# A change to a kernel

A Trainium2 kernel in raw Bass. Each change is traced through the code before it is run; then its result is given, and at the end why.

## The inputs

From the reference program:

~~~python
kernel_name = 'mk_seq_postln_d2_jaxref_r4_e9c903'
~~~

The reference program's inputs, by name, type and shape:

~~~text
L0_attn_x: float32 [8, 512, 256]
L0_attn_Wqkv: float32 [256, 768]
L0_attn_Wproj: float32 [256, 256]
L0_attn_bproj: float32 [256]
L0_attn_alpha: float32 [16]
L0_attn_beta: float32 [16]
L0_attn_gamma: float32 [16]
L0_attn_A: float32 [4, 32, 32]
L0_attn_Wphi1: float32 [4, 32, 16]
L0_attn_bphi1: float32 [4, 16]
L0_attn_Wphi2: float32 [4, 16, 4]
L0_attn_bphi2: float32 [4, 4]
L0_attn_Wpsi1: float32 [4, 32, 32]
L0_attn_bpsi1: float32 [4, 32]
L0_attn_ln_g: float32 [4, 32]
L0_attn_ln_b: float32 [4, 32]
L0_attn_Wpsi2: float32 [4, 32, 4]
L0_attn_bpsi2: float32 [4, 4]
L0_attn_mixing: float32 [4]
L0_attn_temp_scale: float32 []
L0_ffn_slot_query: float32 [1, 16, 256]
L0_ffn_d_Wq: float32 [256, 256]
L0_ffn_d_Wk: float32 [256, 256]
L0_ffn_d_Wv: float32 [256, 256]
L0_ffn_d_Wo: float32 [256, 256]
L0_ffn_d_bq: float32 [256]
L0_ffn_d_bk: float32 [256]
L0_ffn_d_bv: float32 [256]
L0_ffn_d_bo: float32 [256]
L0_ffn_c_Wq: float32 [256, 256]
L0_ffn_c_Wk: float32 [256, 256]
L0_ffn_c_Wv: float32 [256, 256]
L0_ffn_c_Wo: float32 [256, 256]
L0_ffn_c_bq: float32 [256]
L0_ffn_c_bk: float32 [256]
L0_ffn_c_bv: float32 [256]
L0_ffn_c_bo: float32 [256]
L0_ffn_e_ln_g: float32 [16, 256]
L0_ffn_e_ln_b: float32 [16, 256]
L0_ffn_e_W1: float32 [16, 256, 1024]
L0_ffn_e_b1: float32 [16, 1024]
L0_ffn_e_Wg: float32 [16, 256, 1024]
L0_ffn_e_bg: float32 [16, 1024]
L0_ffn_e_W2: float32 [16, 1024, 256]
L0_ffn_e_b2: float32 [16, 256]
L1_attn_Wq: float32 [256, 256]
L1_attn_Wk: float32 [256, 256]
L1_attn_Wv: float32 [256, 256]
L1_attn_Wo: float32 [256, 256]
L1_attn_gn_weight: float32 [256]
L1_attn_gn_bias: float32 [256]
L1_ffn_wqkv: float32 [2, 256, 1536]
L1_ffn_q_scale: float32 [2, 64]
L1_ffn_k_scale: float32 [2, 64]
L1_ffn_wo: float32 [2, 512, 256]
L1_ffn_ln_g: float32 [2, 256]
L1_ffn_ln_b: float32 [2, 256]
L1_ffn_w1: float32 [2, 256, 1364]
L1_ffn_b1: float32 [2, 1364]
L1_ffn_w2: float32 [2, 682, 256]
L1_ffn_b2: float32 [2, 256]
~~~

## The kernel

This version passes the check below. Parts that the changes do not touch are left out, as marked.

~~~python
import concourse.bass as bass
from concourse import mybir
from contextlib import ExitStack
F32 = mybir.dt.float32
BF16 = mybir.dt.bfloat16
ACT = mybir.ActivationFunctionType
ALU = mybir.AluOpType
AX = mybir.AxisListType
P = 128
SEQS, TOKENS, CH = 8, 512, 256
TILES = TOKENS // P
CHUNKS = CH // P
EPS = 1e-5
def split(ap, *sizes):
    names = "abcd"[:len(sizes)]
    return ap.rearrange(f"p ({' '.join(names)}) -> p {' '.join(names)}", **dict(zip(names, sizes)))
# ... lines 17 to 20 left out
def repeated(ap, count):
    return ap.unsqueeze(1).to_broadcast([ap.shape[0], count] + list(ap.shape[1:]))
# ... lines 23 to 25 left out
    def wait_ge(self, sem, value):
        if isinstance(sem, str):
            value += self.continues.get(sem, ("", 0))[1] if value else 0
            sem = self.s[sem]
        if value > self.seen.get(id(sem), 0):
            self.seen[id(sem)] = value
            self.e.wait_ge(sem, value)
# ... lines 33 to 38 left out
class Ring:
    def __init__(self, banks, uses, counts):
        self.banks, self.place, self.uses, self.counts = banks, {u: n for n, u in enumerate(uses)}, uses, counts
    def bank(self, use):
        return self.banks[self.place[use] % len(self.banks)]
    def emptied(self, use):
        n = self.place[use] - len(self.banks)
        if n < 0:
            return None
        kind, unit, index = self.uses[n]
        name, per, first, step = self.counts[kind]
# ... lines 50 to 52 left out
        self.arena, self.at, self.end = arena, at, end
# ... lines 54 to 62 left out
def tasks1():
# ... lines 64 to 69 left out
    for k in range(SEQS):
        if k + 1 < SEQS:
# ... lines 72 to 74 left out
            if k:
                for t, step in enumerate(((4 * k + 1, 0), (4 * k + 1, 2), (4 * k + 1, 3), (4 * k + 3, 1))):
                    at[step].append(("v", k + 1, t))
        if k:
# ... lines 79 to 83 left out
            for t, step in enumerate(((4 * k + 2, 3), (4 * k + 3, 0), (4 * k + 3, 2), (4 * k + 3, 3))):
# ... lines 85 to 90 left out
    for n, step in enumerate(((3, 0), (3, 2), (3, 3))):
# ... lines 92 to 99 left out
class Block1:
    SEMS = ["a_made_p", "a_setup", "a_max", "a_exp", "a_av", "a_shift", "a_qk", "a_v", "a_proj", "a_put0", "a_put1", "a_gate", "a_e", "a_whole", "a_vr",
            "a_rows", "a_xTa", "a_m", "a_prep", "a_out", "a_scale", "a_x", "a_xTd", "a_cutv", "a_cutp", "a_gated", "a_inv", "a_stat", "a_rstd", "a_norm", "a_bias",
            "a_dve", "a_pool", "a_st0", "a_st1", "a_fetch0", "a_fetch1", "a_fetch2", "a_fetch3", "a_shl0", "a_shl1", "a_shl2", "a_shl3", "a_sho0", "a_sho1",
            "a_den_s", "a_den_l", "a_inv_s", "a_inv_l"]
    def layout1(self):
        nc, r = self.nc, Columns(self.arena, self.R, self.END)
        self.w1qkv = split(r.take(1536), CHUNKS, 3, CH)
        self.whole = [r.take(2 * TOKENS) for _ in range(2)]
# ... lines 109 to 117 left out
        assert r.at >= self.R + 11296 + PLACE2 * EARLY2
# ... lines 119 to 139 left out
        self.stacks_dram = nc.dram_tensor("stacks", (2 * SEQS, 2, STACK, HALF * TOKENS), BF16).ap()
        self.shift_dram = nc.dram_tensor("shifts", (UNITS, ROWS * UNIT, TOKENS), BF16).ap()
        self.dens_dram = nc.dram_tensor("dens", (SEQS, 2, UNIT, 4 * TOKENS), F32).ap()
# ... lines 143 to 158 left out
    def bank1(self, use):
        return self.psum[:, (self.misc_early if use in self.misc_early.place else self.misc).bank(use)]
# ... lines 161 to 167 left out
        before = None
# ... lines 169 to 200 left out
        for kind, unit, index in TAIL:
# ... lines 202 to 220 left out
    def tensor1_task(self, e, w, kind, unit, index):
# ... lines 222 to 226 left out
        use = (kind, unit, index)
        bank = self.bank1(use)
        if use in self.misc_early.place:
            emptied = self.misc_early.emptied(use)
        else:
            emptied = self.misc.emptied(use) or ("a_vr", 8)
# ... lines 233 to 265 left out
        elif kind == "turn0" or kind == "turn1":
            c = 1 if kind == "turn1" else 0
            w.wait_ge("a_norm", unit + 1)
            for t in range(TILES):
                i = e.transpose(bank[:, t * P:(t + 1) * P], self.x_nat[:, unit, t, c * P:(c + 1) * P], self.ident)
# ... lines 271 to 297 left out
        s, S = self.s, self.S
# ... lines 299 to 342 left out
        for kind, unit, index in TAIL:
# ... lines 344 to 348 left out
        s, S, bank = self.s, self.S, self.bank1((kind, unit, index)) if kind in MISC else None
# ... lines 350 to 397 left out
        s, S = self.s, self.S
# ... lines 399 to 408 left out
        before = None
# ... lines 410 to 424 left out
        for kind, unit, index in TAIL:
# ... lines 426 to 431 left out
    def vector1_setup(self, e, w):
        s, S, own = self.s, self.S, self.own1
# ... lines 434 to 445 left out
        for g in range(4):
            for n in range(3):
                e.tensor_copy(self.shift16[g][:, :, 2 + n], repeated(beta[:, n, 4 * g:4 * g + 4], TILES)).then_inc(own.up(), 1)
# ... lines 449 to 454 left out
    def vector1_shift(self, e, w, n):
# ... lines 456 to 459 left out
        e.tensor_tensor(mx, mx, repeated(self.S("a_beta")[:, 4 * g:4 * g + 4], TILES), ALU.subtract).then_inc(own.up(), 1)
# ... lines 461 to 468 left out
    def vector1_task(self, e, w, kind, unit, index):
# ... lines 470 to 485 left out
        elif kind == "proj":
            x = self.x_nat[:, unit, index]
# ... lines 488 to 498 left out
        elif kind == "apply":
            w.wait_ge("a_rstd", unit + 1)
            self.normalise(e, self.norm1[unit % 2], self.x_nat[:, unit], s["a_norm"])
# ... lines 502 to 506 left out
        elif kind == "slot" and index == 0:
# ... lines 508 to 512 left out
            for f in range(CHUNKS):
                i = e.tensor_tensor(self.q_blk[:, f], repeated(self.q_T[:, f], 16), spread(head_of[:, f], [P, 16, 16]), ALU.mult)
# ... lines 515 to 520 left out
        whole, left, part = self.whole[n % 2][:, 0:TOKENS], self.whole[n % 2][:, TOKENS:], self.parts[n % 2]
# ... lines 522 to 532 left out
        s, S, own, gated = self.s, self.S, self.own1, self.s["a_gated"]
# ... lines 534 to 587 left out
    def gpsimd1_task(self, e, w, kind, unit, index):
# ... lines 589 to 591 left out
        elif kind == "bias":
# ... lines 593 to 595 left out
            e.tensor_tensor(self.x_nat[:, unit], self.x_nat[:, unit], repeated(self.S("a_bproj"), TILES), ALU.add).then_inc(s["a_bias"], 1)
# ... lines 597 to 616 left out
    def sync1(self, e, w):
# ... lines 618 to 621 left out
        e.dma_start(self.wqk, split(self.dram["a_wqk"], CHUNKS, H1, 2 * HD1)).then_inc(s["l_wqk"], 16)
# ... lines 623 to 626 left out
        e.dma_start(self.pieces["small"], self.dram["small"]).then_inc(s["l_small"], 16)
        self.fetch1(e, w, 2)
        self.fetch1(e, w, 3)
        for u, t in self.steps1():
# ... lines 631 to 639 left out
                    w.wait_ge("a_exp", 16 * (n - 3))
                e.dma_start(split(self.stack[n % 4].bitcast(BF16), 2, UNIT * TOKENS)[STACK:STACK + ROWS, 0],
                            self.shift_dram[n].rearrange("(s j) t -> s (j t)", j=UNIT)).then_inc(s["a_shl%d" % (n % 4)], 16)
            if t == 2 and -1 <= u < SEQS - 1:
                self.load1(e, "n", u + 1)
            if t == 2 and u == 0:
                for k, name in enumerate(("d_Wq", "d_WkT")):
                    e.dma_start(self.slot_w[k], split(self.dram[name], CHUNKS, CH)).then_inc(s["l_slot"], 16)
            if t == 2 and u == 2:
                e.dma_start(self.w1proj, split(self.dram["a_wproj"], 2, CH)).then_inc(s["l_wproj"], 16)
            for task in self.at1[u, t]:
                self.sync1_task(e, w, *task)
    def load1(self, e, kind, *sequences):
        xT = split(self.dram["xT"], SEQS, CHUNKS, TOKENS)
        for b in sequences:
            if kind == "x":
                e.dma_start(self.xT[:, b, :, 1:], xT[:, b]).then_inc(self.s["x%d" % b], 16)
            else:
                e.dma_start(self.x_nat[:, b], self.dram["x"][b].rearrange("(t p) c -> p t c", p=P)).then_inc(self.s["n%d" % b], 16)
    def fetch1(self, e, w, u):
        s, (half, g2) = self.s, divmod(u, 2)
        w.wait_ge("a_st0", 48 * (half + 1))
        w.wait_ge("a_st1", 48 * (half + 1))
        if u >= 4:
            w.wait_ge("a_exp", 16 * (u - 3))
        for side in range(2):
            e.dma_start(split(self.stack[u % 4].bitcast(BF16), 2, UNIT * TOKENS)[0:STACK, side],
                        self.stacks_dram[half, side, :, g2 * UNIT * TOKENS:(g2 + 1) * UNIT * TOKENS]).then_inc(s["a_fetch%d" % (u % 4)], 16)
    def sync1_task(self, e, w, kind, unit, index):
        s = self.s
        if kind != "qk":
            return
        n = 2 * unit + index
        if n < 4:
            w.wait_ge("a_cutv", n + 1)
        else:
            w.wait_ge("a_cutp", n - 3)
        part = self.parts[n % 2]
        to = self.stacks_dram[unit, index].rearrange("(n d) (h t) -> n (d h) t", d=HD1, h=HALF)
        if index == 0:
            runs = ((0, part[:, 0:3]), (3, part[:, 0:2]), (5, part[:, 0:1]))
        else:
            runs = ((0, repeated(part[:, 0], 3)), (3, repeated(part[:, 1], 2)), (5, part[:, 2:3]))
        for at, src in runs:
            e.dma_start(to[at:at + src.shape[1]].rearrange("n q t -> q n t"), src).then_inc(s["a_st%d" % index], 16)
# ... lines 685 to 690 stand in the diff
        ("take", 6, 0), ("s", 7, 0), ("s", 8, 0), ("s", 9, 0)]
FIRST_QUERIES, EXPERT_QUERIES = 3, 14
class Block2:
# ... lines 694 to 700 stand in the diff
        r = Columns(self.arena, self.R, self.R + 11296)
        self.work2 = [r.take(2 * TOKENS + 16) for _ in range(2)]
        self.aT2 = [split(r.take(TILES * 2 * P), TILES, 2, P) for _ in range(2)]
        gathered = r.at
        self.gathered = r.take(CHUNKS * H2 * P)
        wide = r.at
        wv, self.wo_d = r.take(512), [split(r.take(512), 2, CH)]
        self.wv_d = self.arena[:, wide:wide + 512 + HD1]
        self.W2 = {n: split(r.take(512), CHUNKS, CH) for n in ("c_Wq", "c_Wk", "c_Wv", "c_Wo")}
        self.W2["d_Wv"] = split(wv, CHUNKS, CH)
        self.ring2_at = r.at
        r = Columns(self.arena, self.R, gathered)
        self.padded = r.take(CHUNKS * EXPERTS * 32)
        self.first_query = split(r.take(1024), CHUNKS, TOKENS)
        slots = r.take(256 * 4 + 32)
        self.o2, self.h2, self.tmp2 = (slots[:, n * 256:(n + 1) * 256] for n in range(3))
        self.headsT = split(slots[:, 256:768], 4, P)
        self.oT, self.st2 = split(slots[:, 768:1024], CHUNKS, P), slots[:, 1024:]
        self.kvT = split(r.take(512), 2, CHUNKS, P)
        self.chosen = split(r.take(512), EXPERTS, 32)
        r = Columns(self.arena, gathered, wide)
        self.e_bias = [r.take(HIDDEN) for _ in range(2)]
        self.u2, self.g2 = r.take(HIDDEN), r.take(HIDDEN)
        r = Columns(self.arena, gathered, wide)
        self.vblk = [split(r.take(256), CHUNKS, P) for _ in range(SEQS)]
        self.hid2 = Columns(self.arena, wide, wide + HIDDEN).take(HIDDEN)
        r = Columns(self.arena, self.ring2_at, self.ring2_at + RING2 * PLACE2)
        self.ring2 = [r.take(PLACE2) for _ in range(RING2)]
        r = Columns(self.arena, self.R + 22336, r.at)
        assert r.end + 512 <= self.END - 512
        self.wo_d.append(split(self.arena[:, r.end:r.end + 512], 2, CH))
        self.kblk = split(r.take(512), CHUNKS, SEQS, 32)
        self.vo = [split(r.take(512), CHUNKS, CH) for _ in range(3)]
# ... lines 734 to 739 stand in the diff
        s, ps, a, b, c = self.s, self.psum, n, n - 1, n - 2
        if n == 0:
            w.wait_ge("a_m", 512)
            w.wait_ge("s_met", 1)
            w.wait_ge("s_con", 1)
            w.wait_ge("a_e", 4 * TILES * UNITS)
        for t in range(2):
            if a < SEQS:
                w.wait_ge("a_xTa", a + 1)
                w.wait_ge("a_xTd", a + 1)
                if a:
                    w.wait_ge("s_add", 2 * (a - 1) + t + 1)
                for k in range(CHUNKS):
                    i = e.matmul(ps[:, t], self.meet[:, k, t * P:(t + 1) * P], self.xT[:, a, k, 1:], start=k == 0, stop=k == 1)
                i.then_inc(s["s_sc"], 1)
            if 0 <= b < SEQS:
                w.wait_ge("s_norm", 2 * b + t + 1)
                if b:
                    w.wait_ge("s_aT", 2 * (b - 1) + t + 1)
                else:
                    w.wait_ge("a_e", 512)
                for k in range(TILES):
                    i = e.transpose(ps[:, 2 + t, k * P:(k + 1) * P], split(self.work2[b % 2][:, 0:1024], 2, TOKENS)[:, t, k * P:(k + 1) * P], self.ident)
                i.then_inc(s["s_turn"], 1)
        if c >= 0 and ("take", n, 0) not in TAIL:
            self.tensor2_take(e, w, c)
    def tensor2_take(self, e, w, c):
        s, ps = self.s, self.psum
        w.wait_ge("s_aT", 2 * c + 2)
        w.wait_ge("a_out", 32)
        if c >= 2:
            w.wait_ge("s_gath", c - 1)
        for k in range(CHUNKS):
            for t in range(TILES):
                i = e.matmul(ps[:, 4 + c % 2, k * 256:(k + 1) * 256], self.x_nat[:, c, t, k * P:(k + 1) * P], self.aT2[c % 2][:, t].rearrange("p t s -> p (t s)"),
                             start=t == 0, stop=t == TILES - 1)
        i.then_inc(s["s_take"], 1)
    def tensor2_queries(self, e, w, units):
        for unit in units:
            self.tensor2_query_half(e, w, unit, 0)
            self.tensor2_query_half(e, w, unit, 1).then_inc(self.s["q_mm"], 1)
    def tensor2_query_half(self, e, w, unit, c):
        b, f = QUERIES[unit]
        if c == 0:
# ... lines 784 to 786 left out
    def tensor2(self, e, w):
# ... lines 788 to 818 left out
        for q in range(4):
            for which in range(2):
                for n in range(2):
# ... lines 822 to 831 left out
                    i.then_inc(s["x_up"], 1)
# ... lines 833 to 843 left out
            for n in range(2):
# ... lines 845 to 850 left out
                i.then_inc(s["x_down"], 1)
# ... lines 852 to 855 left out
            i.then_inc(s["x_down"], 1)
        w.wait_ge("x_out", 4)
        w.wait_ge("q_x", EXPERT_QUERIES)
        for n, name in enumerate(("c_Wk", "c_Wv")):
# ... lines 860 to 863 left out
        for n in range(SEQS + 4):
            a, c, d = n, n - 2, n - 4
            if 0 <= c < SEQS:
                w.wait_ge("c_mul", c + 1)
                for pair in range(2):
                    bank = self.bank2(w, "pT%d" % pair, c)
                    for t in (2 * pair, 2 * pair + 1):
                        for f in range(CHUNKS):
                            at = (2 * (t % 2) + f) * P
                            i = e.transpose(bank[:, at:at + P], self.s2[c % 3][:, (2 * t + f) * P:(2 * t + f + 1) * P], self.ident)
                    i.then_inc(s["c_turn"], 1)
            if a < SEQS:
                w.wait_ge("c_kb", 1)
                w.wait_ge("q_x", 2 * a + 2)
                w.wait_ge("c_sub", a)
                for t in range(TILES):
                    for f in range(CHUNKS):
                        for r in range(4):
                            rows, at = slice(32 * r, 32 * r + 32), 32 * (2 * t + f)
                            i = e.matmul(ps[:, r, at:at + 32], self.query(a)[rows, f, t * P:(t + 1) * P], self.kblk[rows, f, a], start=True, stop=True)
                i.then_inc(s["c_sc"], 1)
                bank = self.bank2(w, "vo", a)
                w.wait_ge("c_vb", a + 1)
                for f in range(CHUNKS):
                    i = e.matmul(bank[:, f * 256:(f + 1) * 256], self.vblk[a][:, f], W["c_Wo"][:, f], start=True, stop=True)
                i.then_inc(s["c_vo"], 1)
                if a < 2:
                    w.wait_ge("k_kv", 2)
                    self.tensor2_queries(e, w, (EXPERT_QUERIES + a,))
            if 0 <= c < SEQS:
                w.wait_ge("c_aT", 2 * c + 2)
                w.wait_ge("c_cp", c + 1)
                for pair in range(2):
                    if c:
                        w.wait_ge("c_x", 2 * (c - 1) + pair + 1)
                    else:
                        w.wait_ge("q_x", len(QUERIES))
                    for t in range(2):
                        for f in range(CHUNKS):
                            i = e.matmul(ps[:, 6 + pair, t * 256:(t + 1) * 256], self.p2[c % 2][:, 2 * pair + t, f], self.vo[c % 3][:, f], start=f == 0, stop=f == 1)
                    i.then_inc(s["c_av"], 1)
            if 0 <= d < SEQS:
                w.wait_ge("c_norm", d + 1)
                for k in range(CHUNKS):
                    bank = self.bank2(w, "turn%d" % k, d)
                    for t in range(TILES):
                        i = e.transpose(bank[:, t * P:(t + 1) * P], self.x_nat[:, d, t, k * P:(k + 1) * P], self.ident)
                    i.then_inc(s["c_put%d" % k], 1)
# ... lines 912 to 919 stand in the diff
    def bank2(self, w, kind, unit):
        uses = self.uses2
        place = uses.index((kind, unit))
        if place >= 2:
            kind, unit = uses[place - 2]
            w.wait_ge(*{"vo": ("c_cp", unit + 1), "pT0": ("c_aT", 2 * unit + 1), "pT1": ("c_aT", 2 * unit + 2), "turn0": ("c_xT0", unit + 1), "turn1": ("c_xT1", unit + 1)}[kind])
        return self.psum[:, 4 + place % 2]
    @property
    def uses2(self):
        uses = []
        for n in range(SEQS + 4):
            uses += [("pT0", n - 2), ("pT1", n - 2)] * (0 <= n - 2 < SEQS) + [("vo", n)] * (n < SEQS) + [("turn0", n - 4), ("turn1", n - 4)] * (0 <= n - 4)
        return uses
    def scalar2_slot(self, e, w, n):
        s, ps, a, b = self.s, self.psum, n, n - 1
        for t in range(2):
            if a < SEQS:
                work = split(self.work2[a % 2][:, 0:1024], 2, TOKENS)
                st = self.work2[a % 2][:, 1024:]
                w.wait_ge("s_neg", 2 * a + t + 1)
                e.activation(work[:, t], work[:, t], ACT.Exp, bias=st[:, t:t + 1], accum_out=st[:, 4 + t:5 + t]).then_inc(s["s_exp"], 1)
            if 0 <= b < SEQS:
                w.wait_ge("s_turn", 2 * b + t + 1)
                if b >= 2:
                    w.wait_ge("s_take", b - 1)
                e.activation(self.aT2[b % 2][:, :, t], split(ps[:, 2 + t], TILES, P), ACT.Copy).then_inc(s["s_aT"], 1)
    def scalar2_queries(self, e, w, units):
        for unit in units:
            b, f = QUERIES[unit]
            w.wait_ge("q_mm", unit + 1)
            e.activation(self.query(b)[:, f], self.psum[:, 7], ACT.Identity, bias=self.S("c_bq")[:, f:f + 1]).then_inc(self.s["q_x"], 1)
    def scalar2(self, e, w):
        s, ps = self.s, self.psum
        self.scalar2_queries(e, w, range(FIRST_QUERIES))
        hidT = split(self.hid2, 8, P)
        for q in range(4):
            for which, out in enumerate((self.u2, self.g2)):
                if q:
                    w.wait_ge("x_turn", 2 * q)
                for n in range(2):
                    w.wait_ge("x_up", 4 * q + 2 * which + n + 1)
                    e.activation(out[:, n * 512:(n + 1) * 512], ps[:, 2 * which + n], ACT.Silu).then_inc(s["x_act"], 1)
                self.scalar2_queries(e, w, self.queries_in(q, which))
            for n in range(2):
                w.wait_ge("x_turn", 2 * q + n + 1)
                if q:
                    w.wait_ge("x_down", 3 * q)
# ... lines 967 to 970 left out
        for n in range(SEQS + 4):
# ... lines 972 to 983 left out
            if 0 <= f < SEQS:
                w.wait_ge("c_rstd", f + 1)
                small, x = self.norm2[f % 2], self.x_nat[:, f]
# ... lines 987 to 1022 left out
    def vector2_take(self, e, w, n):
        s, ps, a, c = self.s, self.psum, n, n - 2
        if c >= 0:
            g_view = split(self.gathered, CHUNKS, H2, SEQS, SLOTS2)
            w.wait_ge("s_take", c + 1)
# ... lines 1028 to 1039 left out
    def vector2(self, e, w):
        s, S, ps, own = self.s, self.S, self.psum, self.own1
# ... lines 1042 to 1066 left out
        for c in range(CHUNKS):
            bias = repeated(split(S("e_b2T"), CHUNKS, SLOTS2)[:, c], SEQS)
# ... lines 1069 to 1071 left out
        for q in range(4):
# ... lines 1073 to 1076 left out
            w.wait_ge("x_down", 3 * q + 2)
            e.tensor_copy(tmp, ps[:, 6, 0:256]).then_inc(s["x_back"], 1)
            w.wait_ge("x_down", 3 * q + 3)
# ... lines 1080 to 1087 left out
        w.wait_ge("k_kv", 1)
        for f in range(CHUNKS):
            kb = split(self.kvT[:, 0, f], SEQS, SLOTS2).unsqueeze(2).to_broadcast([P, SEQS, 2, SLOTS2])
            i = e.tensor_tensor(split(self.kblk[:, f].rearrange("p b c -> p (b c)"), SEQS, 2, SLOTS2), kb, spread(repeated(S("pair_of"), SEQS), [P, SEQS, 2, SLOTS2]), ALU.mult)
        i.then_inc(s["c_kb"], 1)
        w.wait_ge("k_mm", 2)
        self.vector2_kv(e, 1, "c_bv", 1.0)
        for n in range(SEQS + 2):
            a, b, c = n, n - 1, n - 2
            if 0 <= b < SEQS:
                x, den, rden = self.s2[b % 3][:, 0:1024], self.s2[b % 3][:, 1088:1152], self.s2[b % 3][:, 1152:1216]
                w.wait_ge("c_exp", b + 1)
                e.tensor_reduce(den, split(x, 64, SLOTS2), AX.X, ALU.add).then_inc(own.up(), 1)
                w.wait_ge(own.sem, own.n)
                e.reciprocal(rden, den).then_inc(s["c_rden"], 1)
            if a < SEQS:
                x, mx = self.s2[a % 3][:, 0:1024], self.s2[a % 3][:, 1024:1088]
                scores = ps[:, 0:4, 0:256].rearrange("p r (g s) -> p r g s", s=SLOTS2)
                w.wait_ge("c_sc", a + 1)
                e.tensor_reduce(split(mx, 4, 16), scores, AX.X, ALU.max).then_inc(own.up(), 1)
                w.wait_ge(own.sem, own.n)
                if a >= 3:
                    w.wait_ge("c_turn", 2 * (a - 2))
                e.tensor_tensor(x.rearrange("p (g r s) -> p r g s", r=4, s=SLOTS2), scores, spread(split(mx, 4, 16), [P, 4, 16, SLOTS2]), ALU.subtract).then_inc(s["c_sub"], 1)
            if 0 <= c < SEQS:
                for pair in range(2):
                    y = self.x_nat[:, c, 2 * pair:2 * pair + 2]
                    w.wait_ge("c_av", 2 * c + pair + 1)
                    w.wait_ge("s_bias", c + 1)
                    e.tensor_tensor(y, y, split(ps[:, 6 + pair], 2, 256), ALU.add).then_inc(s["c_x"], 1)
                if c >= 2:
                    w.wait_ge("c_norm", c - 1)
                self.stats_of(e, w, "c_x", [2 * c + 1, 2 * c + 1, 2 * c + 2, 2 * c + 2], self.norm2[c % 2], self.x_nat[:, c], s["c_stat"])
        self.vector3_slot(e, w, 0)
    def vector2_kv(self, e, n, bias, scale):
        for f in range(CHUNKS):
            i = e.tensor_scalar(self.kvT[:, n, f], self.psum[:, 6 + n, f * P:(f + 1) * P], self.S(bias)[:, f:f + 1], scale, ALU.add, ALU.mult)
        i.then_inc(self.s["k_kv"], 1)
    def gpsimd2(self, e, w):
        s, st, own = self.s, self.st2, self.ownp1
        w.wait_ge("s_take", SEQS)
        e.memset(self.padded, 0.0).then_inc(s["h_zero"], 1)
        w.wait_ge("h_p", 1)
        e.tensor_scalar(st[:, 9:10], st[:, 7:8], EPS, None, ALU.add).then_inc(s["h_p"], 1)
        w.wait_ge("h_p", 2)
# ... lines 1133 to 1146 stand in the diff
                mv = split(small[:, 24:32], TILES, 2)
                w.wait_ge("c_stat", c + 1)
                e.tensor_scalar(small[:, 40:44], mv[:, :, 0], -1.0, None, ALU.mult).then_inc(own.up(), 1)
                self.rsqrt(e, w, small, own.sem)
                own.up()
                w.wait_ge(own.sem, own.n)
                e.tensor_tensor(small[:, 44:48], small[:, 40:44], small[:, 32:36], ALU.mult).then_inc(s["c_rstd"], 1)
    def gpsimd2_values(self, e, w, b):
        w.wait_ge("k_kv", 2)
        for f in range(CHUNKS):
            vb = split(self.kvT[:, 1, f], SEQS, SLOTS2)[:, b]
            i = e.tensor_tensor(split(self.vblk[b][:, f], 8, SLOTS2), repeated(vb, 8), spread(self.S("head_at"), [P, 8, SLOTS2]), ALU.mult)
        i.then_inc(self.s["c_vb"], 1)
    def sync2(self, e, w):
        s = self.s
        w.wait_ge("a_av", 4 * UNITS)
# ... lines 1163 to 1168 stand in the diff
        for n in ("c_Wq", "c_Wk", "c_Wv", "c_Wo"):
            e.dma_start(self.W2[n], split(self.dram[n], CHUNKS, CH)).then_inc(s["l_cw"], 16)
        for o in range(EARLY2):
            self.expert2(e, o)
        w.wait_ge("a_xTd", SEQS)
        w.wait_ge("a_xTa", SEQS)
# ... lines 1175 to 1193 stand in the diff
    SEMS = ["l_r", "l_decay"]
    CONTINUES = {
        "r_pq": ("a_qk", 32), "r_nat": ("a_v", 32), "r_kt": ("a_exp", 512), "r_st": ("a_shift", 32), "r_own": ("a_av", 128), "r_y": ("a_max", 512), "r_stat": ("a_gate", 9),
        "r_wo": ("a_proj", 32), "r_put0": ("a_put0", 16), "r_put1": ("a_put1", 16),
        "r_qk": ("a_m", 512), "r_mask": ("a_out", 32), "r_a": ("a_scale", 16), "r_sq": ("a_cutv", 4), "r_mean": ("a_inv", 8),
        "r_var": ("a_setup", 1), "r_yn": ("a_e", 512), "r_coef": ("s_con", 1), "r_x": ("a_x", 32), "r_sn": ("a_stat", 16), "r_norm": ("s_met", 1),
        "r_vn": ("a_vr", 32), "r_kn": ("q_x", 16), "r_xTa": ("a_xTa", 16), "r_xTb": ("a_whole", 40),
        "r_cum": ("a_cutp", 28), "r_rs": ("a_bias", 8), "r_rstd": ("a_rstd", 16)}
    def layout3(self):
        ring = Columns(self.arena, self.ring2_at, self.R + 22336)
        self.wq3, self.wkv3, self.wo3 = split(ring.take(512), CHUNKS, CH), split(ring.take(1024), CHUNKS, 2 * CH), split(ring.take(512), CHUNKS, CH)
        self.decay3 = [split(ring.take(1024), CHUNKS, TOKENS) for _ in range(2)]
        low = Columns(self.arena, self.R, self.R + 8224)
        self.a3 = [split(low.take(4 * TOKENS), 4, TOKENS) for _ in range(2)]
        self.qk3 = [split(r.take(2048), 2, CHUNKS, TOKENS) for r in (low, ring)]
        nat = [r.take(2048) for r in (low, ring)]
        self.kn3, self.vn3 = ([split(n[:, at:at + 1024], TILES, CH) for n in nat] for at in (0, 1024))
        state = Columns(self.arena, self.R + 8224, self.R + 8224 + 768)
        self.state3 = [split(state.take(3 * P), 3, P) for _ in range(2)]
        self.yn3 = [split(ring.take(2 * TOKENS), 2, TOKENS) for _ in range(2)]
        self.st3 = split(ring.take(64), 2, 32)
        self.norm3 = [ring.take(64) for _ in range(2)]
        uses = []
        for n in range(SLOTS3):
            uses += [("q", n, 0), ("q", n, 1), ("k", n, 0), ("k", n, 1), ("nat", n, 0), ("nat", n, 1)] * (n < SEQS)
            uses += [("turn0", n - 3, 0), ("turn1", n - 3, 0)] * (0 <= n - 3 < SEQS - 3)
        self.ring3 = Ring([0, 1], uses, {
            "turn0": ("r_xTb", 1, 1, 1), "turn1": ("r_xTa", 1, 1, 1), "q": ("r_qk", 4, 1, 1), "k": ("r_qk", 4, 3, 1), "nat": ("r_vn", 2, 1, 1)})
    def tensor3(self, e, w):
        for n in range(1, SEQS):
            self.tensor3_slot(e, w, n)
        self.tensor3_last(e, w)
    def tensor3_last(self, e, w):
        b = SEQS - 1
        self.tensor3_own(e, w, b, 0)
        w.wait_ge("r_xTb", SEQS - 3)
        w.wait_ge("r_xTa", SEQS - 3)
        self.tensor4_project(e, w, 0, 0)
        self.tensor3_state(e, w, b, 0)
        self.tensor3_state(e, w, b, 1)
        self.tensor4_project(e, w, 0, 1)
        self.tensor3_y(e, w, b, 0)
        self.tensor3_own(e, w, b, 1)
        self.tensor3_y(e, w, b, 1)
        w.wait_ge("r_a", 8 * SEQS)
# ... lines 1239 to 1382 left out
    def tensor3_turn(self, e, w, b, c):
# ... lines 1384 to 1394 left out
        for t in range(TILES):
            i = e.transpose(bank[:, t * P:(t + 1) * P], self.x_nat[:, b, t, c * P:(c + 1) * P], self.ident)
# ... lines 1397 to 1407 left out
    def scalar3_norm(self, e, w, b):
        small, x = self.norm3[b % 2], self.x_nat[:, b]
# ... lines 1410 to 1459 left out
    def vector3_stats(self, e, w, b):
        self.stats_of(e, w, "r_x", [2 * b + 1, 2 * b + 1, 2 * b + 2, 2 * b + 2], self.norm3[b % 2], self.x_nat[:, b], self.s["r_sn"])
    def vector3_add(self, e, w, b, pair):
        x, bank = self.x_nat[:, b, 2 * pair:2 * pair + 2], 5 if b == SEQS - 1 else 4 + pair
# ... lines 1464 to 1498 left out
    def vector3_state(self, e, w, b, g):
# ... lines 1500 to 1502 left out
        e.tensor_tensor(self.state3[g], split(self.psum[:, 2 + g, 0:3 * P], 3, P), repeated(self.S("same_head32"), 3), ALU.mult).then_inc(self.s["r_mask"], 1)
    def vector3_own(self, e, w, b, g):
# ... lines 1505 to 1507 left out
        for j in range(4):
            e.tensor_tensor(split(self.a3[g][:, j], TILES, P), split(self.psum[:, 2 + j], TILES, P), repeated(self.S("causal"), TILES), ALU.mult).then_inc(self.s["r_a"], 1)
# ... lines 1510 to 1520 left out
        e.tensor_scalar(st[:, :, 8:10], split(self.psum[:, 2, 0:4], 2, 2), 1.0 / HD3, None, ALU.mult).then_inc(self.s["r_mean"], 1)
        w.wait_ge("r_mean", b + 1)
        e.tensor_tensor(st[:, :, 10], st[:, :, 8], st[:, :, 8], ALU.mult).then_inc(own.up(), 1)
        w.wait_ge(own.sem, own.n)
        e.tensor_tensor(st[:, :, 11], st[:, :, 9], st[:, :, 10], ALU.subtract).then_inc(self.s["r_var"], 1)
    def vector3_coefficients(self, e, w, b):
        own, st, S = self.own1, self.st3, self.S
        w.wait_ge("r_rs", b + 1)
        if b:
            w.wait_ge("r_yn", 2 * b)
        e.tensor_tensor(st[:, :, 14], st[:, :, 12], S("r_gw"), ALU.mult).then_inc(own.up(), 1)
        w.wait_ge(own.sem, own.n)
        e.tensor_tensor(st[:, :, 15], st[:, :, 8], st[:, :, 14], ALU.mult).then_inc(own.up(), 1)
        w.wait_ge(own.sem, own.n)
        e.tensor_tensor(st[:, :, 16], S("r_gb"), st[:, :, 15], ALU.subtract).then_inc(self.s["r_coef"], 1)
    def gpsimd3(self, e, w):
        for n in range(1, SEQS + 1):
            b, d = n - 1, n - 3
            if d >= 0:
                self.gpsimd3_norm(e, w, d)
            self.gpsimd3_state(e, w, b, 0)
            self.gpsimd3_state(e, w, b, 1)
            if n == SEQS:
                self.gpsimd4_rotary(e, w, 0)
                self.gpsimd4_tile(e, w, 0)
            self.gpsimd3_rsqrt(e, w, b)
    def gpsimd3_norm(self, e, w, b):
        own, small = self.ownp1, self.norm3[b % 2]
        w.wait_ge("r_sn", b + 1)
        e.tensor_scalar(small[:, 40:44], split(small[:, 24:32], TILES, 2)[:, :, 0], -1.0, None, ALU.mult).then_inc(own.up(), 1)
        self.rsqrt(e, w, small, own.sem)
        own.up()
        w.wait_ge(own.sem, own.n)
        e.tensor_tensor(small[:, 44:48], small[:, 40:44], small[:, 32:36], ALU.mult).then_inc(self.s["r_rstd"], 1)
    def gpsimd3_state(self, e, w, b, g):
        own, s3 = self.ownp1, self.state3[g]
        w.wait_ge("r_mask", 2 * b + g + 1)
        e.tensor_tensor(s3[:, 1], s3[:, 1], s3[:, 0], ALU.add).then_inc(own.up(), 1)
        w.wait_ge(own.sem, own.n)
        e.tensor_tensor(s3[:, 2], s3[:, 2], s3[:, 1], ALU.add).then_inc(self.s["r_cum"], 1)
    def gpsimd3_rsqrt(self, e, w, b):
        own, st = self.ownp1, self.st3
        w.wait_ge("r_var", b + 1)
        e.tensor_scalar(st[:, :, 13], st[:, :, 11], EPS, None, ALU.add).then_inc(own.up(), 1)
        w.wait_ge(own.sem, own.n)
        e.tensor_tensor(st[:, :, 12], st[:, :, 13], self.half[:, 0:2], ALU.pow).then_inc(self.s["r_rs"], 1)
    def sync3(self, e, w):
        d = self.dram
        w.wait_ge("x_up", 16)
        e.dma_start(self.wq3, split(d["r_WqT"], CHUNKS, CH)).then_inc(self.s["l_r"], 16)
        e.dma_start(self.wkv3, split(d["r_WkvT"], CHUNKS, 2 * CH)).then_inc(self.s["l_r"], 16)
        e.dma_start(self.wo3, split(d["r_WoT"], CHUNKS, CH)).then_inc(self.s["l_r"], 16)
        for n, name in enumerate(("decay_q", "decay_k")):
            e.dma_start(self.decay3[n], split(d[name], CHUNKS, TOKENS)).then_inc(self.s["l_decay"], 16)
LAYERS, H4, HD4, HID_TILES = 2, 8, 64, 6
PAIRS = H4 // 2
LAYER = SEQS * TILES
TILES4, MLPS = LAYERS * LAYER, LAYERS * SEQS
MLP_FIRST, MLP_STEP = 7, 4
SLOTS4 = MLP_STEP * (MLPS - 1) + MLP_FIRST + 9
PARTS_MLP = [
    [[(4, "gate", 5)], [(4, "lin", 1)], [(4, "lin", 2)], [(0, "shift", 0), (4, "lin", 3)]],
    [[(5, "lin", 5)], [(5, "lin", 4), (1, "hT", 0)], [(1, "hT", 1), (5, "down", 0)], [(5, "down", 1)]],
    [[], [(6, "down", 2), (6, "down", 3)], [(2, "gate", 0)], [(2, "gate", 1)]],
    [[(3, "gate", 2)], [(3, "lin", 0), (7, "back", 0)], [(7, "back", 1), (3, "gate", 3)], [(3, "gate", 4)]]]
PARTS_LAST = {(1, 2): [("shift", 0)]}
LIN_AT = (0, 1, 2, 3, 5, 4)
def mlp_pieces(slot, part):
    found = []
    for since, kind, index in PARTS_MLP[(slot - MLP_FIRST) % MLP_STEP][part - 1]:
        m = (slot - MLP_FIRST - since) // MLP_STEP
        if m == MLPS - 1 and kind in ("shift", "hT"):
            continue
        if 0 <= m < (SEQS if kind == "back" else MLPS):
            found.append((m, kind, index))
    last = slot - MLP_STEP * (MLPS - 1) - MLP_FIRST
    if (last, part) == (2, 2):
        found[1:1] = [(MLPS - 1, "hT", 0), (MLPS - 1, "hT", 1)]
    return found + [(MLPS - 1, kind, index) for kind, index in PARTS_LAST.get((last, part), ())]
def down_use(m, index):
    return ("down", m, index if m == MLPS - 1 else index // 2 * 2)
def halves_before(i):
    return i - -(-i // TILES)
class Block4:
    SEMS = ["m_shifted", "l_wqk4", "l_wv4", "l_wo4", "l_w1", "l_w2", "l_rot", "t_qa", "t_rn", "m_hTa", "m_gelu", "m_half", "m_hp", "m_gate", "m_lin", "m_w2", "t_o"]
    CONTINUES = {
        "t_qk": ("x_up", 16), "t_v": ("x_turn", 8), "t_turn": ("s_turn", 16), "t_sc": ("s_sc", 16), "t_pT": ("c_turn", 16), "t_av": ("c_av", 16), "t_wo": ("q_mm", 16),
        "m_back0": ("s_take", 8), "m_back1": ("c_sc", 8),
        "t_qp": ("c_exp", 8), "t_sq": ("s_exp", 16), "t_vn": ("a_vr", 48), "t_pTa": ("c_aT", 16), "t_oa": ("c_cp", 8), "t_exp": ("x_act", 16), "m_yTa": ("x_hidT", 8),
        "t_pna": ("s_aT", 16),
        "t_kT": ("x_mul", 8), "t_ss": ("x_back", 4), "t_rot": ("h_v", 4), "t_max": ("c_rden", 8), "t_neg": ("c_sub", 8), "t_pn": ("c_x", 16),
        "t_rden": ("a_xTd", 8), "t_pTd": ("s_add", 16), "t_x": ("a_x", 48), "t_norm": ("s_norm", 16), "m_stat": ("a_stat", 24), "m_norm": ("a_norm", 8),
        "m_hTd": ("s_neg", 16), "m_hid": ("k_kv", 2), "m_xw": ("s_gath", 8), "m_yTd": ("x_out", 4), "f_add": ("a_m", 544), "f_stat": ("a_prep", 32),
        "f_norm": ("a_out", 48), "m_rstd": ("a_rstd", 24), "m_bias": ("c_mul", 8), "f_rstd": ("s_bias", 8), "t_rotary": ("a_cutp", 44)}
    def layout4(self):
        top = Columns(self.arena, self.END - 10240, self.END)
        self.wqkv4, self.wo4 = split(top.take(3072), CHUNKS, 3, H4 * HD4), split(top.take(1024), PAIRS, CH)
# ... lines 1618 to 1633 left out
        self.kept_dram = self.nc.dram_tensor("kept_x", (SEQS, P, TILES * CH), F32).ap()
# ... lines 1635 to 1652 left out
        kind, m, index = self.ring4.uses[place]
# ... lines 1654 to 1771 left out
    def tensor4_attend(self, e, w, i):
# ... lines 1773 to 1778 left out
        for pair in range(PAIRS):
# ... lines 1780 to 1789 left out
            for hh in range(2):
                for half, (bank, n) in enumerate(((5, 1), (2, 0))):
# ... lines 1792 to 1794 left out
            for hh in range(2):
                for half, (bank, n) in enumerate(((5, 0), (2, 1))):
# ... lines 1797 to 1809 left out
    def tensor4_mlp(self, e, w, slot, part):
        s = self.s
        for m, kind, index in mlp_pieces(slot, part):
# ... lines 1813 to 1829 left out
            if kind == "back":
                w.wait_ge("m_xw", 2 * m + 2)
                for t in range(TILES):
                    i = e.transpose(bank[:, t * P:(t + 1) * P], self.x_nat[:, b, t, index * P:(index + 1) * P], self.ident)
# ... lines 1834 to 1930 left out
        s, S = self.s, self.S
        for m, kind, index in mlp_pieces(slot, part):
# ... lines 1933 to 1948 left out
    def vector4(self, e, w):
        for n in range(1, SLOTS4):
# ... lines 1951 to 1980 left out
            if d is not None:
                x = self.x_nat[:, d // TILES % SEQS, d % TILES]
# ... lines 1983 to 2039 left out
    def vector4_rotate(self, e, w, i, side):
# ... lines 2041 to 2047 left out
        e.tensor_tensor(a1[:, side], b3, repeated(cos[:, t, side], H4), ALU.mult)
        for half in range(2):
            lo, hi = slice(32 * half, 32 * half + 32), slice(32 - 32 * half, 64 - 32 * half)
            k = e.tensor_tensor(a2[:, side, :, lo], b3[:, :, hi], repeated(sin[:, t, side, lo], H4), ALU.mult)
# ... lines 2052 to 2065 left out
    def vector4_mlp(self, e, w, slot, part):
        s, S, own = self.s, self.S, self.own1
# ... lines 2068 to 2070 left out
        if part == 1:
            for m in range(SEQS, MLPS - 1):
                if slot == MLP_STEP * m + MLP_FIRST + 7:
                    w.wait_ge("f_rstd", m - SEQS + 1)
                    self.normalise(e, self.norm4[1], self.x_nat[:, m - SEQS], s["f_norm"])
        for m, kind, index in mlp_pieces(slot, part):
# ... lines 2077 to 2080 left out
            if kind == "down":
                if index % 2:
                    pair = index // 2
                    x = self.x_nat[:, b, 2 * pair:2 * pair + 2]
# ... lines 2085 to 2105 left out
        for m in range(MLPS - 1):
# ... lines 2107 to 2109 left out
            elif part == 4 and b >= 0 and slot == MLP_STEP * m + MLP_FIRST + 6:
                x = self.x_nat[:, b]
# ... lines 2112 to 2118 left out
    def vector4_finish(self, e, w, m, t):
        s, own, small = self.s, self.own1, self.norm4[1]
        x = self.x_nat[:, m % SEQS]
# ... lines 2122 to 2156 left out
    def gpsimd4_rotary(self, e, w, l):
        rot = self.rot[l]
        w.wait_ge("l_rot", 16 * (l + 1))
        for at, scales in ((0, rot[:, 1024:1152]), (512, rot[:, 1152:1280])):
            table = split(rot[:, at:at + 512], TILES, 2 * HD4)
            e.tensor_tensor(table, table, repeated(scales, TILES), ALU.mult).then_inc(self.s["t_rotary"], 1)
    def gpsimd4_mlp(self, e, w, slot):
        s = self.s
        for m in range(MLPS):
            l, b = divmod(m, SEQS)
            r = slot - MLP_STEP * m - MLP_FIRST
            x = self.x_nat[:, b]
# ... lines 2169 to 2176 left out
            elif r == 1:
# ... lines 2178 to 2181 left out
                e.tensor_tensor(x, x, repeated(self.S(f"b_2{l}"), TILES), ALU.add).then_inc(s["m_bias"], 1)
# ... lines 2183 to 2195 left out
    def sync4(self, e, w):
        s, d = self.s, self.dram
# ... lines 2198 to 2206 left out
        for b in range(SEQS):
            w.wait_ge("r_norm", b + 1)
            e.dma_start(self.kept_dram[b], self.x_nat[:, b].rearrange("p t c -> p (t c)")).then_inc(s["x%d" % b], 16)
# ... lines 2210 to 2235 left out
        for t in range(TILES):
            w.wait_ge("f_norm", SEQS + t)
            e.dma_start(self.out[SEQS - 1].rearrange("(t p) c -> p t c", p=P)[:, t], self.x_nat[:, SEQS - 1, t]).then_inc(s["x%d" % (SEQS - 1)], 16)
        for b in range(SEQS):
            w.wait_ge("x%d" % b, 48 + 16 * TILES if b == SEQS - 1 else 64)
    def shift4(self, e, w, m):
        x, h, done = self.x_nat[:, m % SEQS, :, P:], split(self.hn, TILES, CH)[:, :, P:], self.s["m_shifted"]
# ... lines 2243 to 2247 left out
    def store4(self, e, w, b):
        w.wait_ge("f_norm", b + 1)
        e.dma_start(self.out[b].rearrange("(t p) c -> p t c", p=P), self.x_nat[:, b]).then_inc(self.s["x%d" % b], 16)
class Program(Block1, Block2, Block3, Block4):
    SEMS = ["l_keep", "l_small", "l_late", "l_wq", "l_wk", "l_wv", "l_wproj", "l_wqk", "edge"] + [n % b for n in ("x%d", "n%d") for b in range(SEQS)]
    COLUMNS = 206 * 256 + 448
    def __init__(self, nc, dram, small_at, out):
        self.nc, self.dram, self.small_at, self.out = nc, dram, small_at, out
    def build(self):
# ... lines 2257 to 2260 left out
        with ExitStack() as ctx:
            self.s = {n: ctx.enter_context(nc.semaphore(n)) for names in (Program.SEMS, *(block.SEMS for block in blocks)) for n in names}
            self.s.update({n: self.s[earlier] for n, (earlier, _) in continues.items()})
            self.arena = ctx.enter_context(nc.sbuf_tensor("arena", [P, self.COLUMNS], F32))
# ... lines 2265 to 2273 left out
    def layout(self):
        r = Columns(self.arena, 0, self.COLUMNS)
        self.x_nat = split(r.take(SEQS * TILES * CH), SEQS, TILES, CH)
        self.xT = split(r.take(SEQS * CHUNKS * (TOKENS + 1)), SEQS, CHUNKS, TOKENS + 1)
        self.pieces = {"keep": r.take(self.dram["keep"].shape[-1])}
        self.half, self.const, self.ident16 = r.take(48), r.take(16)[:, 0:2], r.take(64).bitcast(BF16)
        self.small_from = r.at
        self.pieces["small"] = r.take(self.dram["small"].shape[-1])
        self.pieces["late"] = r.take(self.dram["late"].shape[-1])
# ... lines 2283 to 2288 left out
    def S(self, name):
        group, at, n = self.small_at[name]
        return self.pieces[group][:, at:at + n]
# ... lines 2292 to 2315 left out
    def sync(self, e, w):
        s, d = self.s, self.dram
# ... lines 2318 to 2377 left out
    half = np.arange(0, 64, 2, dtype=f4)
# ... lines 2379 to 2394 left out
def _layouts(inp):
    import numpy as np
    I = {k: np.asarray(v) for k, v in inp.items()}
# ... lines 2398 to 2443 left out
    for n in ("d_bo", "c_bo"):
# ... lines 2445 to 2492 left out
def kernel(**inputs):
# ... lines 2494 to 2497 left out
    dram = {n: nc.dram_tensor(f"in_{n}", a.shape, mybir.dt.float32, kind="ExternalInput").ap() for n, a in arrays.items()}
    out = nc.dram_tensor("out_x", (8, 512, 256), mybir.dt.float32, kind="ExternalOutput").ap()
    Program(nc, dram, small_at, out).build()
    r = run_bass_kernel_spmd(nc, [{f"in_{n}": a for n, a in arrays.items()}], core_ids=[0])
    return r.results[0]["out_x"]
~~~

## The check

Each version is built for the chip and then run in the instruction-level simulator with its race detector on. The run must end, and the outputs must be finite and agree with the reference within bounds. A version can fail by a data race, a semaphore race, a deadlock, NaN or inf, wrong values, a read of memory that it has not written, or a refusal by the build. The simulator fills memory that was never written with NaN and refuses most reads of bytes that still belong to an earlier tile. The race detector takes semaphore waits and drains, with what follows from them, as order. Queue order serves between TensorE's matmuls and transposes, except in the row-tile case below; on another engine it does not order a compute instruction's write after an earlier compute instruction's read, whatever the distance. It also counts as data races, when nothing orders them, two engines on one PSUM bank and 32-partition quadrant, reads included; two matmuls from different row tiles of one tiling mode into one bank and quadrant; and two Pool instructions in which different Q7 cores both read or both write the same 16 partitions, the cores being counted from each operand's start partition. A wait on an engine's compute instruction covers its earlier compute instructions. Most reads of SBUF or PSUM bytes last written under another tensor's name are refused, padding included.

## Change 1, to the kernel above

~~~diff
--- before.py
+++ after.py
@@ -685,6 +685,9 @@
 H2, SLOTS2, EXPERTS, HIDDEN = 16, 16, 16, 1024
 RING2, EARLY2, PLACE2 = 5, 3, 4096
 ORDER2 = [(m, 2 * q + n) for q in range(4) for m in ("e_W1", "e_Wg", "e_W2") for n in range(2)]
+EXTRA2 = (RING2, RING2 + 1)
+def ring_use2(o):
+    return o if o < RING2 else o - len(EXTRA2)
 QUERIES = [(b, f) for b in range(SEQS) for f in range(CHUNKS)]
 TAIL = [("gather", 7, 0), ("apply", 6, 0), ("s", 0, 0), ("turn0", 6, 0), ("turn1", 6, 0), ("inverse", 7, 0), ("s", 1, 0), ("s", 2, 0), ("scale", 7, 0), ("scale", 7, 1),
         ("s", 3, 0), ("proj", 7, 0), ("proj", 7, 1), ("s", 4, 0), ("proj", 7, 2), ("proj", 7, 3), ("norm", 7, 0), ("s", 5, 0), ("apply", 7, 0), ("s", 6, 0), ("turn0", 7, 0), ("turn1", 7, 0),
@@ -694,7 +697,7 @@
     SEMS = ["l_slot", "l_dw", "l_cw", "l_eb", "s_mm", "s_blk", "s_met", "s_con", "s_sc", "s_turn", "s_take", "s_add", "s_neg", "s_norm", "s_gath", "s_exp", "s_aT", "s_bias",
             "h_mm", "h_v", "h_p", "h_hT", "h_zero", "q_mm", "q_x", "x_up", "x_act", "x_turn", "x_hidT", "x_down", "x_back", "x_mul", "x_out",
             "k_mm", "k_kv", "c_kb", "c_vb", "c_vo", "c_cp", "c_sc", "c_sub", "c_exp", "c_rden", "c_mul", "c_turn", "c_aT", "c_av", "c_x"]
-    SEMS += ["l_e%d" % n for n in range(RING2)]
+    SEMS += ["l_e%d" % n for n in range(RING2)] + ["l_away", "l_extra0", "l_extra1"]
     CONTINUES = {"c_stat": ("a_stat", 8), "c_rstd": ("a_rstd", 8), "c_norm": ("a_rows", 32), "c_put0": ("a_put0", 8), "c_put1": ("a_put1", 8),
                  "c_xT0": ("a_whole", 32), "c_xT1": ("a_xTa", 8)}
     def layout2(self):
@@ -734,6 +737,8 @@
         self.s2 = [r.take(1024 + 192) for _ in range(3)]
         self.p2 = [split(r.take(1024), TILES, CHUNKS, P) for _ in range(2)]
         self.norm2 = [r.take(64) for _ in range(2)]
+        self.extra2 = [self.x_nat[:, 4 * n:4 * n + 4].rearrange("p b t c -> p (b t c)") for n in range(2)]
+        self.away_dram = self.nc.dram_tensor("away_x", (SEQS, P, TILES * CH), F32).ap()
     def query(self, b):
         return self.xT[:, b - 1, :, 1:] if b else self.first_query
     def tensor2_slot(self, e, w, n):
@@ -912,8 +917,12 @@
             if n == SEQS + 1:
                 self.tensor3_slot(e, w, 0)
     def landed2(self, w, o):
-        w.wait_ge("l_e%d" % (o % RING2), 16 * (o // RING2 + 1))
-        return split(self.ring2[o % RING2], 4, PLACE2 // 4)
+        if o in EXTRA2:
+            w.wait_ge("l_extra%d" % EXTRA2.index(o), 16)
+            return split(self.extra2[EXTRA2.index(o)], 4, PLACE2 // 4)
+        use = ring_use2(o)
+        w.wait_ge("l_e%d" % (use % RING2), 16 * (use // RING2 + 1))
+        return split(self.ring2[use % RING2], 4, PLACE2 // 4)
     def queries_in(self, q, place):
         unit = FIRST_QUERIES + 4 * q + place
         return (unit,) if unit < EXPERT_QUERIES else ()
@@ -1133,14 +1142,14 @@
         e.tensor_tensor(st[:, 8:9], st[:, 9:10], self.half[:, 0:1], ALU.pow).then_inc(s["h_p"], 1)
         w.wait_ge("h_hT", 1)
         for b in range(SEQS):
-            e.tensor_tensor(self.x_nat[:, b], self.x_nat[:, b], repeated(self.S("c_bo"), TILES), ALU.add).then_inc(s["s_bias"], 1)
-        for b in range(SEQS):
             self.gpsimd2_values(e, w, b)
         for n in range(SEQS + 2):
             if n < SEQS:
                 x = split(self.s2[n % 3][:, 0:1024], 64, SLOTS2)
                 w.wait_ge("c_rden", n + 1)
                 e.tensor_tensor(x, x, spread(self.s2[n % 3][:, 1152:1216], [P, 64, SLOTS2]), ALU.mult).then_inc(s["c_mul"], 1)
+                w.wait_ge("n%d" % n, 32)
+                e.tensor_tensor(self.x_nat[:, n], self.x_nat[:, n], repeated(self.S("c_bo"), TILES), ALU.add).then_inc(s["s_bias"], 1)
             if n >= 1 and n - 1 < SEQS:
                 c = n - 1
                 small = self.norm2[c % 2]
@@ -1163,6 +1172,8 @@
         w.wait_ge("a_inv_l", 64 * SEQS)
         w.wait_ge("a_st0", 48 * 16)
         w.wait_ge("a_st1", 48 * 16)
+        for b in range(SEQS - 1):
+            self.away2(e, w, b)
         wo = split(self.dram["d_Wo"], 4, CH)
         e.dma_start(self.W2["d_Wv"], split(self.dram["d_Wv"], CHUNKS, CH)).then_inc(s["l_dw"], 16)
         e.dma_start(self.wo_d[0], wo[:, 0:2]).then_inc(s["l_dw"], 16)
@@ -1175,19 +1186,32 @@
         e.dma_start(self.wo_d[1], wo[:, 2:4]).then_inc(s["l_dw"], 16)
         for o in range(EARLY2, RING2):
             self.expert2(e, o)
+        self.away2(e, w, SEQS - 1)
+        w.wait_ge("l_away", 16 * SEQS)
+        for n, o in enumerate(EXTRA2):
+            w.wait_ge("s_take", 4 * n + 4)
+            m, x = ORDER2[o]
+            e.dma_start(self.extra2[n], self.dram[m][x]).then_inc(s["l_extra%d" % n], 16)
         w.wait_ge("h_mm", 1)
         for n, name in enumerate(("e_b1", "e_bg")):
             e.dma_start(self.e_bias[n][0:EXPERTS], self.dram[name]).then_inc(s["l_eb"], 16)
-        for o in range(len(ORDER2) - RING2):
-            q, half = o // 6, o % 6
+        for o in range(RING2 + len(EXTRA2), len(ORDER2)):
+            earlier = next(k for k in range(o) if k not in EXTRA2 and ring_use2(k) == ring_use2(o) - RING2)
+            q, half = earlier // 6, earlier % 6
             if half < 4:
                 w.wait_ge("x_up", 4 * q + half + 1)
             else:
                 w.wait_ge("x_down", 3 * q + half - 3)
-            self.expert2(e, o + RING2)
+            self.expert2(e, o)
+        for b in range(SEQS):
+            e.dma_start(self.x_nat[:, b].rearrange("p t c -> p (t c)"), self.away_dram[b]).then_inc(s["n%d" % b], 16)
+    def away2(self, e, w, b):
+        w.wait_ge("a_norm", b + 1)
+        e.dma_start(self.away_dram[b], self.x_nat[:, b].rearrange("p t c -> p (t c)")).then_inc(self.s["l_away"], 16)
     def expert2(self, e, o):
         m, x = ORDER2[o]
-        e.dma_start(self.ring2[o % RING2], self.dram[m][x]).then_inc(self.s["l_e%d" % (o % RING2)], 16)
+        use = ring_use2(o)
+        e.dma_start(self.ring2[use % RING2], self.dram[m][x]).then_inc(self.s["l_e%d" % (use % RING2)], 16)
 H3, HD3 = 8, 32
 SLOTS3 = SEQS + 3
 class Block3:
~~~

### Trace

1. Hunks in order.
   - Constants: `EXTRA2 = (5, 6)`. `ring_use2(o)` is o below 5, otherwise o - 2.
   - SEMS: adds `l_away`, `l_extra0`, `l_extra1`.
   - `layout2`: `extra2[n]` is a view of `x_nat[:, 4n:4n+4]`. `away_dram` is a new DRAM tensor (8, 128, 1024).
   - `landed2`: experts 5 and 6 wait on `l_extra*`; the others use the renumbered ring and `l_e*`.
   - `gpsimd2`: the eight `c_bo` adds move into the slot loop, behind `n%d` >= 32.
   - `sync2`, first hunk: away copies of sequences 0..6.
   - `sync2`, second hunk: away copy 7, the wait for all copies, two extra loads, new ring refill waits, restores into `x_nat` on `n%d`, and `expert2` by ring use.

2. Shapes. `x_nat` is split as SEQS, TILES, CH, so a sequence holds 4 * 256 = 1024 columns and four hold 4096 = `PLACE2`. The slice is contiguous, so "p b t c -> p (b t c)" merges. It is F32 in the same arena tensor as `ring2`, so the matmul operands keep type, partitions and tensor name. SBUF does not grow.

3. Semaphore count. Block1 lists 49. Block2 lists 48, plus 5 `l_e`, plus 3 new, making 56. Block3 has 2, Block4 17 and Program 9 + 16 = 25. The sum is 149, against 256 per NeuronCore. How many the builder keeps back is not printed, so only a small doubt stays.

4. Do the away copies read finished data? `away2` waits `a_norm` >= b + 1. The `apply` task raises it by `self.normalise(..., s["a_norm"])`, and `"m_norm": ("a_norm", 8)` shows one increment per sequence. The earlier writers of `x_nat[b]` (load, bias, proj) feed `apply`, and the transposes already read under the same wait. The copies read the final Block1 values.

5. Can the early `a_norm` 7 wait stall the queue in a cycle? `sync2` first waits `a_av` 4*UNITS. In TAIL, `("apply", 6, 0)` stands second, before every "s" slot. Slot weights come from `l_slot`, loaded in `sync1`. Nothing printed before `apply` 6 needs `d_Wv`, `wo_d` or the experts. Away 7 needs `("apply", 7, 0)`, which depends on projection 7 and on slots up to 5, none of which needs the later `sync2` loads on the printed lines. No cycle appears.

6. May extra load 0 overwrite `x_nat[0:4]` too early?
   - It follows `w.wait_ge("l_away", 16 * SEQS)`: 128 is the full total of eight copies, so no partial count passes.
   - It waits `s_take` >= 4. Take c reads `x_nat[:, c]` on TensorE and increments at its last matmul, so the value 4 covers takes 0..3; load 1 waits 8 and covers 4..7.
   - The Block1 transposes of these sequences come earlier on TensorE: TAIL has turns 6 and 7 before the last slot, and the wait covers earlier instructions.
   - The DVE `apply` writes are ordered through `a_norm` and the copies.
   - The old `c_bo` adds, another toucher, are now behind the restores.

   Both loads are ordered after the printed accesses.

7. Ring by hand. Experts 0..4 take places 0..4. Then o = 7 has use 5, place 0; the search wants use 0, so `earlier` = 0 and the wait is `x_up` 1. For o = 11, use 9 wants use 4: k = 4, `x_down` 1. Expert 6 also has use 4, but `k not in EXTRA2` removes it.

   For o = 12, use 10 wants use 5: k = 7, q = 1, half 1, `x_up` 6. For o = 15, k = 10 gives `x_down` 4. The last, o = 23, has use 21 and wants 16: k = 18, q = 3, half 0, `x_up` 13. Each k is the previous tenant of the same place.

8. Landing counts. Expert 7 waits `l_e0` >= 16 * 2, matching its second load there; expert 12 waits 48. The third load is issued only after `x_up` 6, and TensorE met 32 before that use, so two loads of one place never share a semaphore in flight. The extra semaphores get one 16 each.

9. Is there a hang around experts 5 and 6? TensorE stops at `l_extra0` in q = 0. The sync queue needs `s_take` 4 and 8, the copies and `h_mm` 1, all from before the expert phase. Refill o = 7 wants only `x_up` 1. By o = 12 it needs `x_up` 6, which needs experts 5 to 7, all issued by then. It moves on.

10. Do the restores overwrite extra weights still being read? No direct wait stands before the restore loop. But the queue has passed o = 22 (k = 17, q = 2, half 5: `x_down` 8) and o = 23 (`x_up` 13). Expert 5 belongs to q = 0 and expert 6 to q = 1, so their matmuls precede those increments on TensorE, and a wait on an engine's compute instruction covers its earlier compute instructions. The extra loads' writes are ordered too, because TensorE waited for `l_extra*`. `away_dram` is read after `l_away` 128.

11. Can `n%d` be met by the wrong increment? The first load gives 16, the restore 32. Pool waits 32, the full total, with a single restore per semaphore. Work depending on the first 16 ended before `a_norm`, hence before the restore was issued. No CONTINUES entry names `n%d`.

12. The moved adds. The removed block carried no wait of its own; `w.wait_ge("h_hT", 1)` stays above. The add runs after `n%d` 32 and raises `s_bias`, eight times in all, so `("s_bias", 8)` for `f_rstd` still holds. VectorE waits `s_bias` c + 1 before touching `x_nat[:, c]`; statistics, ScalarE normalisation and turns follow from that.

13. Does the move close a cycle? Pool at trip n waits `c_rden` n + 1, raised at the head of VectorE trip n + 1, before that trip's `s_bias` wait. That trip has c = n - 1 and wants `s_bias` n, given at Pool trip n - 1.
    - First: VectorE trip 1 gives `c_rden` 1; Pool trip 0 gives `s_bias` 1; VectorE trip 2 uses it.
    - Middle, n = 4: VectorE trip 5 gives `c_rden` 5, then wants `s_bias` 4 from Pool trip 3, whose own need was `c_rden` 4.
    - Last: VectorE trip 9 wants `s_bias` 8 from Pool trip 7, which needs `c_rden` 8 from VectorE trip 8.

    Pool then waits `c_stat` n at trip n, produced in VectorE trip n + 1 with `s_bias` n already given. The restores need no Pool work of this loop: `x_up` 13 comes from the expert phase, before `k_kv`. No cycle.

14. Pool neighbours. The multiply writes `s2`, the add writes `x_nat`, and both start at partition 0, so each core keeps its own partitions. ScalarE parts of Block2 are left out; one touching `x_nat` in the expert phase would matter, but none is shown.

15. Forecast. The riskiest access is the restore over `x_nat` while experts 5 and 6 might still be read. It is closed by the refill waits ending at `x_down` 8 and `x_up` 13. The overwrite before it is closed by `l_away` 128 and `s_take` 4 and 8. No fault follows from the printed lines, so a pass is expected; hidden readers of `x_nat` and the semaphore budget remain as doubts.

Verdict before the run: it passes the check (chance of passing: 83 in 100).

### Result

The version failed with a data race.

~~~text
RaceCondition: Single-core race (core 0)
WRITE(arena) without proper synchronization with prior op WRITE(arena) that updates l_e0 to 80, but this WRITE only waited on l_e0 >= 64. Both are SDMA packets (numbered per (queue, engine) ring, over the whole run, in the order their producers registered them): prior is packets on HWDGE queue of SP (qSPDynamicHW) engines 0,1,2,3,4,5,6,7,8,9,10,11,12,13,14,15 (#289 on engine 0); current is packets on HWDGE queue of SP (qSPDynamicHW) engines 0,1,2,3,4,5,6,7,8,9,10,11,12,13,14,15 (#299 on engine 0): same ring (engine 0), but no packet from #289 up to (not including) #299 carries DMB or WB, and a [cut]
Prior Instruction I-25929 :  SP DMACopy wait:S[x_down]>=8 out=[dt.float32@arena_set+31680:[[53184, 128], [1, 4096]]] in=[dt.float32@in_e_W2_set+3145728:[[4096, 128], [1, 4096]]] queue=qSPDynamicHW mode=Copy oob_is_err=True cce_op=AluOpType.bypass single_packet=False ant_dge_precooked=True  update:S[l_e0]+=16
Current Instruction I-25941 :  SP DMACopy wait:S[x_up]>=16 out=[dt.float32@arena_set+31680:[[53184, 128], [1, 512]]] in=[dt.float32@in_r_WqT_set:[[512, 128], [1, 512]]] queue=qSPDynamicHW mode=Copy oob_is_err=True cce_op=AluOpType.bypass single_packet=False ant_dge_precooked=True  update:S[l_r]+=16
~~~

## Trying a fix

The prior write is `expert2(22)`: it waits `x_down` >= 8, loads `e_W2` index 6, and raises `l_e0` to 80. The current write is `sync3`'s `r_WqT` load to the same arena offset, 31680; it waits only `x_up` >= 16. The tail is cut after "and a". `layout3` lays `wq3`, `wkv3`, `wo3` and both `decay3` tables over the 4096 columns of place 0. Before the change expert 20, an `e_Wg` half, was its last tenant, so `x_up` 16 sufficed. The new `ring_use2` line gives expert 22 use 20, hence place 0, and its matmuls end at `x_down` 3 * 3 + 1 = 10. `sync3` must wait for 10 before its first load, which orders all five. No other printed DMA reuses the ring on an outdated count.

~~~diff
--- before.py
+++ after.py
@@ -1592,4 +1592,5 @@
         d = self.dram
         w.wait_ge("x_up", 16)
+        w.wait_ge("x_down", 10)
         e.dma_start(self.wq3, split(d["r_WqT"], CHUNKS, CH)).then_inc(self.s["l_r"], 16)
         e.dma_start(self.wkv3, split(d["r_WkvT"], CHUNKS, 2 * CH)).then_inc(self.s["l_r"], 16)
~~~

TensorE waits for `l_e0` 80 before it reads expert 22, so `x_down` 10 orders both that load and its reads before all five `sync3` loads. No cycle is seen: experts 22 and 23 and the restores are issued earlier on the queue. Place 1 now ends with expert 23, but its next writers likely follow later TensorE work. Left-out readers of `x_nat` or of the ring remain the main risk, as the first race may have hidden another. Chance of passing: 85 in 100.

The patched version passed the check.

The run confirms that `x_down` 10 before the first `sync3` load closes the race, and the check found no second fault behind it; the patched version was not run on a chip. The expert matmuls and their calls of `landed2` stand in left-out lines of `tensor2`, so the wait for `l_e0` 80 ahead of `x_down` 10 is borne out by the run and not by a printed call. It cures the fault and keeps the whole change. It gives up the overlap of the `sync3` loads with expert 22's down matmuls. `w.wait_ge("x_up", 16)` is now redundant, since TensorE raises `x_up` 16 before `x_down` 10.

## Why change 1 failed

New data may go over a place only after its last tenant has landed and been read. The Trainium skill's DMA page gives the ground: a later DMA may start while an earlier one on the same queue and engine has not finished writing, so the order to rely on comes from a wait on the earlier DMA's completion semaphore. Here that wait can be TensorE's, passed on by `x_down`. Before the change, `o % RING2` kept both `e_W2` experts of q = 3 in places 2 and 3, outside these loads. A chip could compute with spoiled weights; not run.

The trace in hindsight. No step visited `sync3` or `layout3`. Step 7 checked "Each k is the previous tenant of the same place", so it covered only tenants inside the expert ring. It stopped at expert 23 without asking who takes the places next, and step 15 then took the restores for the riskiest overwrite. Step 15's "No fault follows from the printed lines" was false, since `layout3`, `sync3` and the new `ring_use2` are all printed.

The assumption was that renumbering matters only within `sync2` and `landed2`. The printed code showed otherwise: `ring = Columns(self.arena, self.ring2_at, self.R + 22336)` puts the next weights on place 0, and step 7's own rule gives expert 22 use 20.

The recounted numbers of steps 3, 7, 8 and 13 hold: 149 semaphores, `x_up` 6 and 13, `x_down` 1 and 4. Step 10's order for the restores also holds, and the patched version passed with it unchanged.

To carry over. When a change renumbers a ring's slots, list the last tenant of each slot and check that the next user of those bytes, in a later phase too, is ordered after that tenant's landing and final read, by its own wait or through other waits.
